# Pipelined attention tail: transposes, normalisation, output projection and gated residual worked in pairs of token chunks

A Trainium2 kernel in raw Bass, reviewed for correctness before it was run.

## The reference

~~~python
import numpy as np
import jax
import jax.numpy as jnp
def _softmax(x, axis=-1):
    return jax.nn.softmax(x, axis=axis)
def _gelu(x):
    return jax.nn.gelu(x, approximate=True)
def _silu(x):
    return jax.nn.silu(x)
def _sigmoid(x):
    return jax.nn.sigmoid(x)
def _layernorm(x, axis=-1, eps=1e-05):
    m = jnp.mean(x, axis=axis, keepdims=True)
    v = jnp.var(x, axis=axis, keepdims=True)
    return (x - m) / jnp.sqrt(v + eps)
def _scatter_add(tgt, idx, src, axis=0):
    return tgt.at[idx].add(src)
def _segment_sum(src, seg, n):
    return jax.ops.segment_sum(src, seg, n)
kernel_name = 'mk_recurrent_d2_jaxref_r8_5a699d'
def setup_inputs(seed: int=0):
    np.random.seed(seed)
    _w = jnp.asarray
    def _L0_attn_setup():
        import math
        import jax, jax.numpy as jnp
        import numpy as np
        B, T, D = (2, 256, 256)
        NH, NKV = (32, 8)
        HD = D // NH
        key = jax.random.key(seed)
        kx, kq, kk, kv, ko = jax.random.split(key, 5)
        s = 1.0 / math.sqrt(D)
        return {'x': jax.random.normal(kx, (B, T, D), dtype=jnp.float32), 'wq': jax.random.normal(kq, (D, NH * HD), dtype=jnp.float32) * s, 'wk': jax.random.normal(kk, (D, NKV * HD), dtype=jnp.float32) * s, 'wv': jax.random.normal(kv, (D, NKV * HD), dtype=jnp.float32) * s, 'wo': jax.random.normal(ko, (NH * HD, D), dtype=jnp.float32) * s}
    _L0_attn_in = _L0_attn_setup()
    def _L0_ffn_setup():
        import jax, jax.numpy as jnp
        import numpy as np
        NUM_EXPERTS = 32
        TOP_K = 4
        HIDDEN = 256
        INTER = 96
        key = jax.random.key(seed)
        k1, k2, k3, k4 = jax.random.split(key, 4)
        hidden_states = jax.random.normal(k1, (4, 64, HIDDEN), dtype=jnp.float32)
        gate = jax.random.normal(k2, (HIDDEN, NUM_EXPERTS), dtype=jnp.float32) * 0.02
        gate_up_proj = jax.random.normal(k3, (NUM_EXPERTS, HIDDEN, 2 * INTER), dtype=jnp.float32) * 0.02
        down_proj = jax.random.normal(k4, (NUM_EXPERTS, INTER, HIDDEN), dtype=jnp.float32) * 0.02
        return {'hidden_states': hidden_states, 'gate': gate, 'gate_up_proj': gate_up_proj, 'down_proj': down_proj}
    _L0_ffn_in = _L0_ffn_setup()
    def _L1_attn_setup():
        import jax, jax.numpy as jnp
        import numpy as np
        NV, NK, DK, DV, KC = (32, 16, 128, 128, 4)
        EPS = 1e-06
        def _silu(x):
            return x * jax.nn.sigmoid(x)
        def _l2norm(x):
            return x * jax.lax.rsqrt(jnp.sum(x * x, axis=-1, keepdims=True) + EPS)
        def _gated_delta_rule(q, k, v, g, beta):
            tm = lambda x: jnp.moveaxis(x, 1, 0)
            B, T, H = (q.shape[0], q.shape[1], q.shape[2])
            S0 = jnp.zeros((B, H, q.shape[-1], v.shape[-1]), q.dtype)
            def step(S, xs):
                qt, kt, vt, gt, bt = xs
                S = S * jnp.exp(gt)[..., None, None]
                kS = jnp.einsum('bhk,bhkv->bhv', kt, S)
                S = S + bt[..., None, None] * kt[..., :, None] * (vt - kS)[..., None, :]
                o = jnp.einsum('bhk,bhkv->bhv', qt, S)
                return (S, o)
            _, o = jax.lax.scan(step, S0, (tm(q), tm(k), tm(v), tm(g), tm(beta)))
            return jnp.moveaxis(o, 0, 1)
        key = jax.random.key(seed)
        ks = jax.random.split(key, 10)
        B, T, D = (2, 512, 256)
        key_dim, value_dim = (NK * DK, NV * DV)
        conv_dim = 2 * key_dim + value_dim
        s = 0.02
        return {'hidden_states': jax.random.normal(ks[0], (B, T, D), jnp.float32), 'W_qkv': jax.random.normal(ks[1], (D, conv_dim), jnp.float32) * s, 'W_z': jax.random.normal(ks[2], (D, value_dim), jnp.float32) * s, 'W_b': jax.random.normal(ks[3], (D, NV), jnp.float32) * s, 'W_a': jax.random.normal(ks[4], (D, NV), jnp.float32) * s, 'conv_w': jax.random.normal(ks[5], (conv_dim, KC), jnp.float32) * 0.2, 'dt_bias': jnp.ones((NV,), jnp.float32), 'A_log': jnp.log(jax.random.uniform(ks[6], (NV,), jnp.float32, 0.5, 16.0)), 'norm_w': jnp.ones((DV,), jnp.float32), 'W_out': jax.random.normal(ks[7], (value_dim, D), jnp.float32) * s}
    _L1_attn_in = _L1_attn_setup()
    def _L1_ffn_setup():
        import jax, jax.numpy as jnp
        import numpy as np
        H = 256
        I = 176
        E = 8
        K = 2
        B, S = (2, 256)
        key = jax.random.key(seed)
        k0, k1, k2, k3, k4 = jax.random.split(key, 5)
        scale = 1.0 / np.sqrt(H)
        x = jax.random.normal(k0, (B, S, H), dtype=jnp.float32)
        Wr = jax.random.normal(k1, (H, E), dtype=jnp.float32) * scale
        Wg = jax.random.normal(k2, (E, H, I), dtype=jnp.float32) * scale
        Wu = jax.random.normal(k3, (E, H, I), dtype=jnp.float32) * scale
        Wd = jax.random.normal(k4, (E, I, H), dtype=jnp.float32) * (1.0 / np.sqrt(I))
        return {'x': x, 'Wr': Wr, 'Wg': Wg, 'Wu': Wu, 'Wd': Wd}
    _L1_ffn_in = _L1_ffn_setup()
    _d = {'L0_attn_x': _L0_attn_in['x'], 'L0_attn_wq': _L0_attn_in['wq'], 'L0_attn_wk': _L0_attn_in['wk'], 'L0_attn_wv': _L0_attn_in['wv'], 'L0_attn_wo': _L0_attn_in['wo'], 'L0_ffn_gate': _L0_ffn_in['gate'], 'L0_ffn_gate_up_proj': _L0_ffn_in['gate_up_proj'], 'L0_ffn_down_proj': _L0_ffn_in['down_proj'], 'L1_attn_W_qkv': _L1_attn_in['W_qkv'], 'L1_attn_W_z': _L1_attn_in['W_z'], 'L1_attn_W_b': _L1_attn_in['W_b'], 'L1_attn_W_a': _L1_attn_in['W_a'], 'L1_attn_conv_w': _L1_attn_in['conv_w'], 'L1_attn_dt_bias': _L1_attn_in['dt_bias'], 'L1_attn_A_log': _L1_attn_in['A_log'], 'L1_attn_norm_w': _L1_attn_in['norm_w'], 'L1_attn_W_out': _L1_attn_in['W_out'], 'L1_ffn_Wr': _L1_ffn_in['Wr'], 'L1_ffn_Wg': _L1_ffn_in['Wg'], 'L1_ffn_Wu': _L1_ffn_in['Wu'], 'L1_ffn_Wd': _L1_ffn_in['Wd']}
    _x0 = _d['L0_attn_x']
    _d['L0_attn_x'] = jax.random.normal(jax.random.fold_in(jax.random.key(seed), 1), (1, 1024, 256), dtype=_x0.dtype)
    del _x0
    return _d
def reference(L0_attn_x, L0_attn_wq, L0_attn_wk, L0_attn_wv, L0_attn_wo, L0_ffn_gate, L0_ffn_gate_up_proj, L0_ffn_down_proj, L1_attn_W_qkv, L1_attn_W_z, L1_attn_W_b, L1_attn_W_a, L1_attn_conv_w, L1_attn_dt_bias, L1_attn_A_log, L1_attn_norm_w, L1_attn_W_out, L1_ffn_Wr, L1_ffn_Wg, L1_ffn_Wu, L1_ffn_Wd):
    def _L0_attn_ref(x, wq, wk, wv, wo):
        import math
        import jax, jax.numpy as jnp
        import numpy as np
        B, T, D = (2, 256, 256)
        NH, NKV = (32, 8)
        HD = D // NH
        bsz, seqlen, _ = x.shape
        q = (x @ wq).reshape(bsz, seqlen, NH, HD).transpose(0, 2, 1, 3)
        k = (x @ wk).reshape(bsz, seqlen, NKV, HD).transpose(0, 2, 1, 3)
        v = (x @ wv).reshape(bsz, seqlen, NKV, HD).transpose(0, 2, 1, 3)
        rep = NH // NKV
        k = jnp.repeat(k, rep, axis=1)
        v = jnp.repeat(v, rep, axis=1)
        att = jnp.einsum('bhqd,bhkd->bhqk', q.astype(jnp.float32), k.astype(jnp.float32)) / math.sqrt(HD)
        mask = jnp.triu(jnp.ones((seqlen, seqlen), dtype=bool), k=1)
        att = jnp.where(mask[None, None, :, :], -jnp.inf, att)
        att = jax.nn.softmax(att, axis=-1)
        y = jnp.einsum('bhqk,bhkd->bhqd', att, v.astype(jnp.float32)).astype(q.dtype)
        y = y.transpose(0, 2, 1, 3).reshape(bsz, seqlen, NH * HD)
        return y @ wo
    def _L0_ffn_ref(hidden_states, gate, gate_up_proj, down_proj):
        import jax, jax.numpy as jnp
        import numpy as np
        NUM_EXPERTS = 32
        TOP_K = 4
        HIDDEN = 256
        INTER = 96
        batch_size = hidden_states.shape[0]
        x = hidden_states.reshape(-1, HIDDEN)
        num_tokens = x.shape[0]
        router_logits = jnp.einsum('TD,DE->TE', x, gate)
        routing_weights = jax.nn.softmax(router_logits.astype(jnp.float32), axis=-1)
        top_k_weights, top_k_indices = jax.lax.top_k(routing_weights, TOP_K)
        top_k_weights = top_k_weights / top_k_weights.sum(axis=-1, keepdims=True)
        top_k_weights = top_k_weights.astype(x.dtype)
        router_weights = jnp.zeros((num_tokens, NUM_EXPERTS), dtype=x.dtype)
        token_indices = jnp.broadcast_to(jnp.arange(num_tokens)[:, None], top_k_indices.shape)
        router_weights = router_weights.at[token_indices, top_k_indices].set(top_k_weights)
        gate_up = jnp.einsum('TD,EDF->TEF', x, gate_up_proj)
        g, u = jnp.split(gate_up, 2, axis=-1)
        gated = u * jax.nn.silu(g)
        next_states = jnp.einsum('TEF,EFD->TED', gated, down_proj)
        next_states = (next_states * router_weights[..., None]).sum(axis=1)
        return next_states.reshape(batch_size, -1, HIDDEN)
    def _L1_attn_ref(hidden_states, W_qkv, W_z, W_b, W_a, conv_w, dt_bias, A_log, norm_w, W_out):
        import jax, jax.numpy as jnp
        import numpy as np
        NV, NK, DK, DV, KC = (32, 16, 128, 128, 4)
        EPS = 1e-06
        def _silu(x):
            return x * jax.nn.sigmoid(x)
        def _l2norm(x):
            return x * jax.lax.rsqrt(jnp.sum(x * x, axis=-1, keepdims=True) + EPS)
        def _gated_delta_rule(q, k, v, g, beta):
            tm = lambda x: jnp.moveaxis(x, 1, 0)
            B, T, H = (q.shape[0], q.shape[1], q.shape[2])
            S0 = jnp.zeros((B, H, q.shape[-1], v.shape[-1]), q.dtype)
            def step(S, xs):
                qt, kt, vt, gt, bt = xs
                S = S * jnp.exp(gt)[..., None, None]
                kS = jnp.einsum('bhk,bhkv->bhv', kt, S)
                S = S + bt[..., None, None] * kt[..., :, None] * (vt - kS)[..., None, :]
                o = jnp.einsum('bhk,bhkv->bhv', qt, S)
                return (S, o)
            _, o = jax.lax.scan(step, S0, (tm(q), tm(k), tm(v), tm(g), tm(beta)))
            return jnp.moveaxis(o, 0, 1)
        B, T, D = hidden_states.shape
        key_dim, value_dim = (NK * DK, NV * DV)
        mixed = hidden_states @ W_qkv
        z = (hidden_states @ W_z).reshape(B, T, NV, DV)
        beta = jax.nn.sigmoid(hidden_states @ W_b)
        a = hidden_states @ W_a
        g = -jnp.exp(A_log) * jax.nn.softplus(a + dt_bias)
        xp = jnp.pad(mixed, ((0, 0), (KC - 1, 0), (0, 0)))
        conv = sum((xp[:, i:i + T, :] * conv_w[:, i] for i in range(KC)))
        mixed = _silu(conv)
        q, k, v = jnp.split(mixed, [key_dim, 2 * key_dim], axis=-1)
        q = q.reshape(B, T, NK, DK)
        k = k.reshape(B, T, NK, DK)
        v = v.reshape(B, T, NV, DV)
        rep = NV // NK
        q = jnp.repeat(q, rep, axis=2)
        k = jnp.repeat(k, rep, axis=2)
        q = _l2norm(q) * DK ** (-0.5)
        k = _l2norm(k)
        o = _gated_delta_rule(q, k, v, g, beta)
        var = jnp.mean(o * o, axis=-1, keepdims=True)
        o = o * jax.lax.rsqrt(var + 1e-06) * norm_w * _silu(z)
        return o.reshape(B, T, value_dim) @ W_out
    def _L1_ffn_ref(x, Wr, Wg, Wu, Wd):
        import jax, jax.numpy as jnp
        import numpy as np
        H = 256
        I = 176
        E = 8
        K = 2
        B, S = (2, 256)
        router_logits = jnp.einsum('bsh,he->bse', x, Wr)
        probs = jax.nn.softmax(router_logits.astype(jnp.float32), axis=-1)
        topk_w, topk_idx = jax.lax.top_k(probs, K)
        topk_w = topk_w / jnp.sum(topk_w, axis=-1, keepdims=True)
        onehot = jax.nn.one_hot(topk_idx, E, dtype=topk_w.dtype)
        combine = jnp.einsum('bsk,bske->bse', topk_w, onehot)
        g = jnp.einsum('bsh,ehi->besi', x, Wg)
        u = jnp.einsum('bsh,ehi->besi', x, Wu)
        h = jax.nn.silu(g) * u
        y = jnp.einsum('besi,eih->besh', h, Wd)
        out = jnp.einsum('bse,besh->bsh', combine.astype(x.dtype), y)
        return out
    x = L0_attn_x
    xn = _layernorm(x, axis=-1)
    s = _L0_attn_ref(xn, L0_attn_wq, L0_attn_wk, L0_attn_wv, L0_attn_wo)
    g = _silu(_L0_ffn_ref(xn, L0_ffn_gate, L0_ffn_gate_up_proj, L0_ffn_down_proj))
    x = x + s * g
    xn = _layernorm(x, axis=-1)
    s = _L1_attn_ref(xn, L1_attn_W_qkv, L1_attn_W_z, L1_attn_W_b, L1_attn_W_a, L1_attn_conv_w, L1_attn_dt_bias, L1_attn_A_log, L1_attn_norm_w, L1_attn_W_out)
    g = _silu(_L1_ffn_ref(xn, L1_ffn_Wr, L1_ffn_Wg, L1_ffn_Wu, L1_ffn_Wd))
    x = x + s * g
    return x
_drawn_inputs = setup_inputs
def setup_inputs(seed=0):
    import zlib
    import numpy as np
    out = dict(_drawn_inputs(seed))
    spreads = {'L1_attn_dt_bias': (1.0, 0.6), 'L1_attn_norm_w': (1.0, 0.6)}
    factors = {'L0_attn_wq': 8.0,
     'L0_attn_wk': 8.0,
     'L0_attn_wv': 8.0,
     'L0_attn_wo': 8.0,
     'L0_ffn_gate': 8.0,
     'L0_ffn_gate_up_proj': 8.0,
     'L0_ffn_down_proj': 8.0,
     'L1_attn_W_qkv': 4.528,
     'L1_attn_W_z': 4.567,
     'L1_attn_W_b': 8.0,
     'L1_attn_W_a': 8.0,
     'L1_attn_conv_w': 4.551,
     'L1_attn_A_log': 8.0,
     'L1_attn_W_out': 4.544,
     'L1_ffn_Wr': 5.241,
     'L1_ffn_Wg': 4.948,
     'L1_ffn_Wu': 4.63,
     'L1_ffn_Wd': 4.614}
    for name, (base, spread) in spreads.items():
        noise = np.random.default_rng([zlib.crc32(name.encode()), seed]).standard_normal(out[name].shape)
        drawn = base * np.exp(spread * noise) if base else spread * noise
        out[name] = jnp.asarray(drawn.astype(out[name].dtype))
    for name, factor in factors.items():
        out[name] = (out[name] * factor).astype(out[name].dtype)
    return out
~~~

## The kernel before

This version passed the check below.

Parts that the change does not touch are left out, as marked.

~~~python
from contextlib import ExitStack
import numpy as np
import concourse.bass as bass
from concourse import mybir
ALU = mybir.AluOpType
ACT = mybir.ActivationFunctionType
AX = mybir.AxisListType
F32 = mybir.dt.float32
BF16 = mybir.dt.bfloat16
I32 = mybir.dt.int32
U32 = mybir.dt.uint32
P = 128
T, D = 1024, 256
NC = T // P
KT = D // P
HALF = 512
NH, NKV, HD = 32, 8, 8
REP = NH // NKV
E0, TOP0, F0 = 32, 4, 96
G0 = 4
TILES_MAX = TOP0 * T // (TOP0 * P) - 1
SLOTS = 2 * E0 * P
E1, TOP1, F1 = 8, 2, 176
TILES1 = E1 * F1 // P
ESEL = 32
NV, NK, DK = 32, 16, 128
TAPS = 4
LEVELS = 7
UNITS = 2 * NC
NEG = -1e30
PAIRS = [(0, 0), (0, 1), (0, 2), (1, 0), (1, 1), (2, 0)]
QROWS = HD * len(PAIRS)
STACK_DMAS = len(PAIRS) + 3
SCALE = float(HD) ** -0.5
LN_EPS = 1e-5
# ... lines 36 to 105 left out
def build(nc, x, w_attn, w_o, gate0, gu0, down0, w_conv, w_tap, w_z, w_out, w_ba, dt_bias, a_log, norm_w,
          router1, gu1, down1, out):
    with ExitStack() as ctx:
        m = Memory()
        def sb(name, shape, dt=F32):
            return ctx.enter_context(nc.sbuf_tensor(name, shape, dt))
        m.ps = ctx.enter_context(nc.psum_tensor("ps", [P, 8, HALF], F32))
        m.s_cleared = ctx.enter_context(nc.semaphore("stacks_cleared"))
        m.k_ones = ctx.enter_context(nc.sbuf_tensor("k_ones", [P, 1], F32))
        m.scratch_q = nc.dram_tensor("scratch_q", [3, NH * HD, T], BF16).ap()
        m.scratch_k = nc.dram_tensor("scratch_k", [3, NKV * HD, T], BF16).ap()
# ... lines 117 to 133 left out
        with ExitStack() as l0:
            def sb0(name, shape, dt=F32):
                return l0.enter_context(nc.sbuf_tensor(name, shape, dt))
# ... lines 137 to 146 left out
            m.s_stack = [l0.enter_context(nc.semaphore(f"stack_loaded_{g}")) for g in range(4)]
            m.s_rows = l0.enter_context(nc.semaphore("down_rows_laid"))
            m.s_zeroed = l0.enter_context(nc.semaphore("slots_zeroed"))
            m.s_mst = l0.enter_context(nc.semaphore("m_stored"))
            m.s_mld = [l0.enter_context(nc.semaphore(f"m_stacked_{n}")) for n in range(2)]
            m.s_ystored = [l0.enter_context(nc.semaphore(f"slot_outputs_stored_{b}")) for b in range(2)]
            m.down_rows = nc.dram_tensor("scratch_down", [E0, F0, D], F32).ap()
            m.slots_x = nc.dram_tensor("scratch_slots_x", [SLOTS, D], F32).ap()
            m.slots_y = nc.dram_tensor("scratch_slots_y", [SLOTS, D], F32).ap()
            m.scratch_m = [nc.dram_tensor(f"scratch_m{n}", [3 * heads, T], BF16).ap()
# ... lines 157 to 167 left out
        m.egc_rows = nc.dram_tensor("scratch_egc", [NV + 2, T], F32).ap()
        m.x_rows = nc.dram_tensor("scratch_x", [T, D], F32).ap()
# ... lines 170 to 185 left out
def stage_inputs(nc, m, x, w_attn, w_o, gate0, down0):
    with ExitStack() as ctx:
        def sb(name, shape, dt=F32):
            return ctx.enter_context(nc.sbuf_tensor(name, shape, dt))
        def sem(name):
            return ctx.enter_context(nc.semaphore(name))
        ps = m.ps
        NQ, NKC = NH * HD, NKV * HD
# ... lines 194 to 231 left out
        E_OF, E_NEXT, E_SHIFT, E_THR, E_BASE = range(5)
# ... lines 233 to 238 left out
        def _(sp):
            sp.dma_start(m.x[:], x.rearrange("b (c p) d -> p (b c) d", p=P)).then_inc(in_x, 16)
            sp.dma_start(wa[:, :, 0:NQ + 2 * NKC], w_attn.rearrange("(k p) n -> p k n", p=P)).then_inc(in_w, 16)
            sp.dma_start(wa[:, :, NQ + 2 * NKC:], gate0.rearrange("(k p) n -> p k n", p=P)).then_inc(in_w, 16)
            sp.dma_start(m.w_o[:], w_o.rearrange("(k p) n -> p k n", p=P)).then_inc(in_wo, 16)
            sp.wait_ge(s_clear, 1)
            for i in range(SLOTS // T):
                sp.dma_start(m.slots_x[T * i:T * (i + 1), :].rearrange("(p a) d -> p (a d)", p=P),
                             m.yacc[:].rearrange("p c d -> p (c d)")).then_inc(m.s_zeroed, 16)
            for k in range(KT):
                sp.wait_ge(s_parts, k + 1)
# ... lines 250 to 260 left out
        def _(pool):
            step = Chain(pool, s_pool)
            g = nc.gpsimd
            def select(ap, op, base, pattern, cm, fill):
                step.link(g.affine_select(out=ap, in_=ap, compare_op=op, fill=fill, base=base,
                                          pattern=pattern, channel_multiplier=cm))
            g.memset(m.yacc[:], 0.0).then_inc(s_clear, 1)
            step(g.memset(m.minus_half[:], -0.5))
            step(g.memset(m.plus_half[:], 0.5))
            step.link(g.memset(m.ident[:], 0.0))
            select(m.ident[:], ALU.not_equal, 0, [[-1, P]], 1, 1.0)
            g.tensor_copy(m.identb[:], m.ident[:]).then_inc(s_ident, 1)
            step.link(g.memset(m.vaug[:], 0.0))
            g.memset(m.vaug[:, :, :, HD:HD + 1], 1.0).then_inc(s_vzero, 1)
# ... lines 275 to 407 left out
        def _(act):
            for k in range(KT):
                act.wait_ge(s_tr, k + 1)
                nc.scalar.copy(m.xnT[:, k, :], ps[:, 2 * k:2 * k + 2, :].rearrange("p b n -> p (b n)")).then_inc(s_xnT, 1)
            for n in range(3):
                rows, src, parts = split_of(n)
                act.wait_ge(s_proj, n + 1)
                nc.scalar.copy(parts[0], src).then_inc(s_split, 1)
            act.wait_ge(s_top, 1)
            nc.scalar.activation(m.wsel[:], m.wsel[:], ACT.Exp).then_inc(s_exp, 1)
STEPS = 2 * E0 // G0
GROUP_OPS = 22
FIRST_OP = 60
EARLY = 6
def first_op(g):
    return FIRST_OP + g * 7 + (g + 3) // 4
def stage_maxima_and_moe0(nc, m, gu0):
    OPS = NKV * GROUP_OPS
    M_STEP = 13
    M_OP = EARLY * GROUP_OPS + 2
    assert first_op(STEPS) == OPS and first_op(M_STEP) >= M_OP
    with ExitStack() as ctx:
        def sb(name, shape, dt=F32):
            return ctx.enter_context(nc.sbuf_tensor(name, shape, dt))
        def sem(name):
            return ctx.enter_context(nc.semaphore(name))
# ... lines 434 to 466 left out
        def _(sp):
# ... lines 468 to 499 left out
            for g in range(2, STEPS // 2):
# ... lines 501 to 506 left out
                if g == 2:
                    sp.wait_ge(s_sc, (NKV - 5) * GROUP_OPS + 1)
                    load_stacks(sp, m, NKV - 1)
            with sp.Fori(0, STEPS // 4) as j:
# ... lines 511 to 522 left out
        def _(pool):
# ... lines 524 to 526 left out
            for c in range(NC):
# ... lines 528 to 530 left out
                if c == 3:
                    for group in range(3, 5):
                        pool_clear_stacks(g, m, group)
            for group in range(5, NKV):
                pool_clear_stacks(g, m, group)
            step.link(g.memset(m.lmask[:], 1.0))
# ... lines 537 to 544 left out
        def _(pe):
# ... lines 546 to 582 left out
            def turn(g, h):
# ... lines 584 to 587 left out
                for k in range(KT):
                    for t in range(2):
                        mm = pe.transpose(ps[:, 0, (2 * k + t) * P:(2 * k + t + 1) * P], xg[:, g % 2, 2 * h + t, k * P:(k + 1) * P], m.ident[:])
                mm.then_inc(s_t, 1)
            def turn_m(late, h, count):
# ... lines 593 to 595 left out
                for c in range(4):
                    mm = pe.transpose(ps[0:3 * nh, 0, c * P:(c + 1) * P], m3_of(late)[:, 4 * h + c, :], m.ident[:])
                mm.then_inc(s_t, 1)
            def gate_up(g, which, half):
# ... lines 600 to 653 left out
        def _(act):
            def copy_turned(g, h):
                act.wait_ge(s_t, turn_count(g, h) + 1)
                if h == 0 and g > 1:
                    act.wait_ge(s_gu, 2 * (g - 2) + 2)
                nc.scalar.copy(xgT[:, g % 2, :, 2 * h * P:2 * (h + 1) * P], ps[:, 0, :].rearrange("p (k n) -> p k n", k=KT)).then_inc(s_xt, 1)
            def copy_m(late, h, count):
                act.wait_ge(s_t, count + 1)
                rows = 3 * (NH - REP * EARLY) if late else 3 * REP * EARLY
                nc.scalar.copy(mT[late][:, h * HALF:(h + 1) * HALF], ps[0:rows, 0, :]).then_inc(s_xt, 1)
            def copy_output(g, h):
                act.wait_ge(s_d, 2 * g + h + 1)
                if h == 0 and g > 1:
                    act.wait_ge(m.s_ystored[g % 2], 16 * (g // 2))
                nc.scalar.copy(ys[:, g % 2, 2 * h:2 * h + 2, :], ps[:, 1, :].rearrange("p (t d) -> p t d", d=D)).then_inc(s_yc, 1)
            copy_turned(0, 0)
            copy_turned(0, 1)
# ... lines 671 to 699 left out
        def _(dve):
            step = Chain(dve, s_dve)
            def maximum(n):
# ... lines 703 to 705 left out
                if op == 0:
                    dst, src = m.mpart[:, 0, h0:h0 + REP], ps[:, b, :].rearrange("p (h n) -> p h n", n=P)
                elif op == 1:
                    dst, src = m.mpart[:, 1, h0:h0 + REP], ps[:, b:b + 2, :].rearrange("p b (h n) -> p (b h) n", h=2)
                elif op < 6:
                    qt, h = op // 2 + 1, 2 * (op % 2)
                    dst, src = m.mpart[:, qt, h0 + h:h0 + h + 2], ps[:, b:b + 2, 0:(qt + 1) * P]
                else:
                    qt, h = divmod(op - 6, REP)
                    qt += 4
                    dst, src = m.mpart[:, qt, h0 + h:h0 + h + 1], ps[:, b:b + 2, :].rearrange("p b n -> p (b n)")[:, 0:(qt + 1) * P]
                dve.wait_ge(s_sc, n + 1)
                dve.tensor_reduce(dst, src, AX.X, ALU.max).then_inc(s_max, 1)
            def split_m(late):
                lo, hi = (REP * EARLY, NH) if late else (0, REP * EARLY)
# ... lines 721 to 726 left out
                    step.link(dve.tensor_copy(part_b[:, :, part, :], neg))
                    step.link(dve.tensor_copy(part_f[:, :, part, :], part_b[:, :, part, :]))
                    if part < 2:
                        step.link(dve.tensor_tensor(neg, neg, part_f[:, :, part, :], ALU.subtract))
                dve.sem_inc(s_m3, 1)
            def gate(g):
                dve.wait_ge(s_th, g + 1)
                if g:
                    dve.wait_ge(s_h, g)
                dve.scalar_tensor_tensor(out=gs[:], in0=th[:, g % 2, :], scalar=1.0, in1=ps[0:F0, 2, :],
                                         op0=ALU.add, op1=ALU.mult).then_inc(s_gs, 1)
            def hidden(g):
                dve.wait_ge(s_gs, g + 1)
                dve.wait_ge(s_gu, 2 * g + 2)
                if g > 1:
                    dve.wait_ge(s_d, 2 * (g - 2) + 2)
                dve.scalar_tensor_tensor(out=hid[:, g % 2, :], in0=gs[:], scalar=0.5, in1=ps[0:F0, 3, :],
                                         op0=ALU.mult, op1=ALU.mult).then_inc(s_h, 1)
            for n in range(FIRST_OP):
                maximum(n)
            for g in range(STEPS):
                for n in range(first_op(g), first_op(g + 1)):
                    if n == first_op(g) + 5:
                        gate(g)
                    if n == first_op(g) + 7:
                        hidden(g)
                    if n == M_OP:
                        split_m(0)
                    maximum(n)
                if first_op(g + 1) - first_op(g) < 8:
                    hidden(g)
            split_m(1)
def stage_attention(nc, m):
    with ExitStack() as ctx:
        def sb(name, shape, dt=F32):
            return ctx.enter_context(nc.sbuf_tensor(name, shape, dt))
        def sem(name):
            return ctx.enter_context(nc.semaphore(name))
        ps = m.ps
        m.oT = sb("oT", [P, NKV, T])
        vst = sb("v_stage", [P, NC, 32])
        pr = sb("probs", [P, 2, REP, T])
        w_yn = m.xn
        inv = sb("inv_sum", [P, NC, NH])
        yT = m.xnT
        tanh_y = m.oT[:, 0:2, :].rearrange("p g (c d) -> p (g c) d", d=D)
        got = m.rows_out
        s_got, s_mix = [sem(f"token_outputs_in_{b}") for b in range(2)], sem("outputs_mixed")
        s_v, s_sc, s_pr, s_pv, s_o = sem("v_staged"), sem("scores_made"), sem("probs_made"), sem("pv_made"), sem("o_copied")
        s_ot, s_inv, s_yn, s_yt, s_yT, s_s, s_dve = (sem("o_transposed"), sem("inv_made"), sem("y_normed"), sem("y_transposed"),
                                              sem("yT_made"), sem("s_made"), sem("dve_steps"))
        block = ctx.enter_context(nc.Block())
        UN = NC * REP
        @block.sync
        def _(sp):
            sp.wait_ge(m.s_mst, 32)
            sp.dma_start(m.qst[QROWS:QROWS + 3, REP * EARLY:, :], m.scratch_m[1].rearrange("(s h) t -> s h t", s=3)).then_inc(m.s_mld[1], 16)
        @block.gpsimd
        def _(pool):
            for b in range(2):
                pool.wait_ge(m.s_ystored[b], 16 * STEPS // 2)
            for c in range(NC):
                if c > 1:
                    pool.wait_ge(s_mix, c - 1)
                for n in range(TOP0):
                    nc.gpsimd.indirect_dma_start(got[:, c % 2, n, :], None, m.slots_y,
                                                 bass.IndirectOffsetOnAxis(ap=m.slot[:, c, n:n + 1], axis=0)).then_inc(s_got[c % 2], 16)
        @block.tensor
        def _(pe):
            def group(i):
                def pv(kt):
                    pe.wait_ge(s_pr, i * UN + REP * (kt + 1) + 3)
                    if kt == 0:
                        pe.wait_ge(s_v, i + 1)
                        pe.wait_ge(s_o, i + 1)
                    for half in range(2):
                        lo = max(kt * P, half * HALF)
                        hi = (half + 1) * HALF
                        if lo >= hi:
                            continue
                        for h in range(REP):
                            mm = pe.matmul(ps[32 * h:32 * h + 32, 6 + half, lo - half * HALF:HALF], vst[:, kt, :],
                                           pr[:, kt % 2, h, lo - kt * P:hi - kt * P], start=kt == 0, stop=kt == 4 * half + 3)
                    mm.then_inc(s_pv, 1)
                for kt in range(NC):
                    cols = T - kt * P
                    for h in range(REP):
                        n = kt * REP + h
                        b0 = 2 * (n % 3)
                        pe.wait_ge(s_pr, i * UN + n + 1)
                        done = 0
                        while done < cols:
                            w = min(HALF, cols - done)
                            mm = pe.matmul(ps[:, b0 + done // HALF, 0:w], m.kst[:, bass.ds(i, 1), kt * P:(kt + 1) * P],
                                           m.qst[:, bass.ds(i * REP + h, 1), kt * P + done:kt * P + done + w],
                                           start=True, stop=done > 0)
                            if done == 0:
                                mm = pe.matmul(ps[:, b0, 0:P], m.identb[:], m.future[:], start=False, stop=True)
                            done += w
                        mm.then_inc(s_sc, 1)
                    if kt:
                        pv(kt - 1)
                pv(NC - 1)
            pe.sem_inc(s_pv, 2)
            pe.wait_ge(m.s_mld[0], 16)
            with pe.Fori(0, EARLY) as i:
                group(i)
            pe.wait_ge(m.s_mld[1], 16)
            with pe.Fori(EARLY, NKV) as i:
                group(i)
            for c in range(NC):
                b0 = 2 * (c % 2)
                if c == 0:
                    pe.wait_ge(s_o, NKV + 1)
                if c >= 2:
                    pe.wait_ge(s_yn, c - 1)
                for g in range(NKV):
                    mm = pe.transpose(ps[:, b0 + g // 4, (g % 4) * P:(g % 4 + 1) * P], m.oT[:, g, c * P:(c + 1) * P], m.ident[:])
                mm.then_inc(s_ot, 1)
            pe.wait_ge(s_yn, NC)
            for k in range(KT):
                for c in range(NC):
                    mm = pe.transpose(ps[:, 4 + 2 * k + c // 4, (c % 4) * P:(c % 4 + 1) * P],
                                      w_yn[:, c, k * P:(k + 1) * P], m.ident[:])
            mm.then_inc(s_yt, 1)
            pe.wait_ge(s_yT, 1)
            for c in range(NC):
                for k in range(KT):
                    mm = pe.matmul(ps[:, c // 2, (c % 2) * D:(c % 2 + 1) * D], yT[:, k, c * P:(c + 1) * P], m.w_o[:, k, :],
                                   start=k == 0, stop=k == KT - 1)
            mm.then_inc(s_s, 1)
        @block.scalar
        def _(act):
            act.sem_inc(s_pr, 3)
            with act.Fori(0, NKV) as i:
                for kt in range(NC):
                    cols = T - kt * P
                    act.wait_ge(s_pv, i * NC + kt + 1)
                    for h in range(REP):
                        n = kt * REP + h
                        act.wait_ge(s_sc, i * UN + n + 1)
                        nc.scalar.activation(pr[:, kt % 2, h, 0:cols],
                                             ps[:, 2 * (n % 3):2 * (n % 3) + 2, :].rearrange("p b n -> p (b n)")[:, 0:cols],
                                             ACT.Exp, scale=SCALE).then_inc(s_pr, 1)
            act.wait_ge(s_yt, 1)
            act.wait_ge(s_mix, NC)
            nc.scalar.copy(yT[:].rearrange("p k t -> p (k t)"), ps[:, 4:8, :].rearrange("p b n -> p (b n)")).then_inc(s_yT, 1)
            nc.scalar.activation(tanh_y, m.yacc[:], ACT.Tanh, scale=0.5).then_inc(s_inv, 1)
        @block.vector
        def _(dve):
            step = Chain(dve, s_dve)
            dve.sem_inc(s_o, 1)
            for i in range(NKV):
                dve.wait_ge(s_pv, i * NC + 2)
                dve.tensor_copy(vst[:], m.vaug[:, i, :, :]).then_inc(s_v, 1)
                dve.wait_ge(s_got[i % 2], 16 * TOP0 * (i // 2 + 1))
                step.link(dve.tensor_scalar(m.yacc[:, i, :], got[:, i % 2, 0, :], m.wsel[:, i, 0:1], None, ALU.mult))
                for n in range(1, TOP0):
                    op = dve.scalar_tensor_tensor(out=m.yacc[:, i, :], in0=got[:, i % 2, n, :], scalar=m.wsel[:, i, n:n + 1],
                                                  in1=m.yacc[:, i, :], op0=ALU.mult, op1=ALU.add)
                    if n < TOP0 - 1:
                        step.link(op)
                op.then_inc(s_mix, 1)
                dve.wait_ge(s_pv, (i + 1) * NC + 2)
                dve.tensor_copy(m.oT[:, i, :], ps[:, 6:8, :].rearrange("p b n -> p (b n)")).then_inc(s_o, 1)
            for c in range(NC):
                dve.wait_ge(s_ot, c + 1)
                src = ps[:, 2 * (c % 2):2 * (c % 2) + 2, :].rearrange("p b (g d) -> p (b g) d", d=32)
                step.link(dve.reciprocal(inv[:, c, :], src[:, :, HD]))
                dve.tensor_tensor(w_yn[:, c, :].rearrange("p (h d) -> p h d", d=HD), src[:, :, 0:HD],
                                  inv[:, c, :].unsqueeze(2).broadcast_to([P, NH, HD]), ALU.mult).then_inc(s_yn, 1)
            dve.wait_ge(s_inv, 1)
            step.link(dve.scalar_tensor_tensor(out=m.yacc[:], in0=tanh_y, scalar=1.0, in1=m.yacc[:], op0=ALU.add, op1=ALU.mult))
            dve.wait_ge(s_s, 1)
            src = ps[:, 0:4, :].rearrange("p b (c d) -> p (b c) d", d=D)
            step.link(dve.scalar_tensor_tensor(out=m.yacc[:], in0=m.yacc[:], scalar=0.5, in1=src, op0=ALU.mult, op1=ALU.mult))
            step.link(dve.tensor_tensor(m.x[:], m.x[:], m.yacc[:], ALU.add))
def stage_store(nc, m, out):
    with ExitStack() as ctx:
        s_out = ctx.enter_context(nc.semaphore("out_stored"))
        block = ctx.enter_context(nc.Block())
        @block.sync
        def _(sp):
            sp.dma_start(out.rearrange("b (c p) d -> p (b c) d", p=P), m.x[:]).then_inc(s_out, 16)
            sp.wait_ge(s_out, 16)
BLK = 16
NB = P // BLK
FIRST = 4
DOUBLINGS = [(lv, e) for lv in range(FIRST, LEVELS) for e in range(2)]
ND = len(DOUBLINGS)
NT = ND - 2
LO, HI = slice(0, P // 2), slice(P // 2, P)
SUBS = 2 * BLK
SUB_BANKS = [(0, (0, 1, 12)), (1, (2, 3, 13, 14)), (2, (4, 5, 6)), (3, (7, 8, 9, 10, 11))]
A1_BANK = 4
MOE_UNITS = 2 * TILES1
CONV_TANH = (6, 9, 11, 14)
def stage_l1(nc, m, router1, w_ba, dt_bias, a_log, norm_w, w_tap, gu1, down1, w_conv, w_z, w_out):
    with ExitStack() as ctx:
        def sb(name, shape, dt=F32):
            return ctx.enter_context(nc.sbuf_tensor(name, shape, dt))
        def sem(name):
            return ctx.enter_context(nc.semaphore(name))
        ps = m.ps
        wc = sb("w_conv_st", [P, KT, 4 * P])
        wz = sb("w_z_st", [P, KT, 2 * P])
        wo = sb("w_out_st", [P, 2, D])
        tap = sb("tap_st", [P, 4, TAPS])
        raw = sb("raw", [P, 4, TAPS - 1 + T])
        cv = sb("conv", [P, 4, T])
        thc = sb("tanh_conv", [P, T])
        egr = sb("decay_rows", [P, 2, T])
        kqe = sb("kq_decayed", [P, 2, 2, T])
        ss = sb("sumsq", [P, 2, NC])
        sse = sb("sumsq_k_eps", [P, NC])
        rn = sb("rsqrt_k", [P, NC])
        rk2 = sb("rsqrt_k_sq", [P, NC])
        irk = sb("norm_k", [P, NC])
        epsq = sb("eps_q", [P, NC])
        NAMES = {n: i for i, n in enumerate(("a1", "etot"))}
        scal = sb("unit_scalars", [P, len(NAMES), 2, NC])
        knat = sb("k_nat", [P, NC, P])
# ... lines 949 to 974 left out
        ro = sb("o_rsqrt", [P, NC, 2])
        oT = m.xn[:].rearrange("p c d -> p (c d)").rearrange("p (e t) -> p e t", e=2)
        y = m.x
        x_in = vnat[:].rearrange("p e c n -> p (e c n)").rearrange("p (c d) -> p c d", d=D)
# ... lines 979 to 1030 left out
        s_vt, s_vn, s_qt, s_q = sem("v_transposed"), sem("v_nat_made"), sem("P_transposed"), sem("Q_begun")
        s_x, s_xt, s_y, s_yt, s_t, s_pt = (sem("X_made"), sem("X_taken"), sem("QX_made"), sem("QX_taken"), sem("Q_transposed"),
                                           sem("P_made"))
        s_ot, s_ote, s_op, s_ya = sem("o_transposed"), sem("oT_made"), sem("out_made"), sem("y_added")
        s_ks, s_r, s_w, s_wa = sem("KS_made"), sem("R_made"), sem("W_made"), sem("W_copied")
        s_su, s_S, s_aw, s_o = sem("S_update"), sem("S_made"), sem("O_made"), sem("O_copied")
        s_zp, s_tz, s_zs, s_oz, s_var, s_rr, s_og = (sem("z_made"), sem("z_tanh"), sem("z_silu"), sem("oz_made"),
                                                     sem("o_var_made"), sem("o_rsqrt_made"), sem("og_made"))
# ... lines 1039 to 1046 left out
        SU_BANK = (2, 0)
# ... lines 1048 to 1055 left out
        def _(sp):
            def decay_rows(pair):
                sp.dma_start(egr[:].rearrange("p e t -> p (e t)"), pair.rearrange("h t -> (h t)").unsqueeze(0).broadcast_to([P, 2 * T])
                             ).then_inc(s_egr, 16)
            sp.dma_start(wr[:, :, 0:E1], router1.rearrange("(k p) n -> p k n", p=P)).then_inc(in_r, 16)
# ... lines 1061 to 1078 left out
            with sp.Fori(0, NK) as i:
# ... lines 1080 to 1086 left out
                decay_rows(m.egc_rows[bass.ds(2 * i + 2, 2), :])
            sp.wait_ge(s_o, NK * NC + 1)
            sp.dma_start(x_in, m.x_rows.rearrange("(c p) d -> p c d", p=P)).then_inc(s_xin, 16)
        @block.tensor
        def _(pe):
# ... lines 1092 to 1101 left out
            def turn_kq(r, j, base=6):
# ... lines 1103 to 1107 left out
                for q in range(4):
                    c = 4 * (j % 2) + q
                    mm = pe.transpose(ps[:, base + j % 2, q * P:(q + 1) * P], cv[:, 1 - j // 2, c * P:(c + 1) * P], m.ident[:])
                mm.then_inc(s_kqt, 1)
            def turn_v(e, bank):
                for c in range(NC):
                    mm = pe.transpose(ps[:, bank + c // 4, (c % 4) * P:(c % 4 + 1) * P], cv[:, 2 + e, c * P:(c + 1) * P], m.ident[:])
                mm.then_inc(s_vt, 1)
            def turn_outputs(i, n):
# ... lines 1117 to 1119 left out
                for c in range(4):
                    mm = pe.transpose(ps[:, n, c * P:(c + 1) * P], o[:, 4 * half + c, e, :], m.ident[:])
                mm.then_inc(s_ot, 1)
            def project_out(i, n):
# ... lines 1124 to 1127 left out
                for c in (2 * n, 2 * n + 1):
                    for e in range(2):
                        mm = pe.matmul(ps[:, n, (c % 2) * D:(c % 2 + 1) * D], oT[:, e, c * P:(c + 1) * P], wo[:, e, :],
                                       start=e == 0, stop=e == 1)
                mm.then_inc(s_op, 1)
# ... lines 1133 to 1143 left out
            def moe_gate_up(u):
                half, b = u // TILES1, u % 2
                cols = slice(half * HALF, (half + 1) * HALF)
                pe.wait_ge(s_wgu[b], 16 * (u // 2 + 1))
                if u >= 2:
# ... lines 1149 to 1154 left out
                if u == 0:
                    pe.wait_ge(s_w3, 1)
                    for c in range(NC):
                        mm = pe.transpose(ps[0:3 * ESEL, 2 + c // 4, (c % 4) * P:(c % 4 + 1) * P], w3f[:, c, :], m.ident[:])
                    mm.then_inc(s_wt, 1)
                if u >= 1:
# ... lines 1161 to 1220 left out
            with pe.Fori(0, NK) as i:
                pe.wait_ge(s_gm, i + 1)
                for b in range(4):
                    if b == 2:
                        pe.wait_ge(s_yc, 2)
                    if b == 3:
                        pe.wait_ge(s_o, i * NC + 1)
                    pe.matmul(ps[:, b, :], m.after[:], chunks(gm_q[:, b // 2, 4 * (b % 2):4 * (b % 2) + 4, :]),
                              start=True, stop=False)
# ... lines 1230 to 1232 left out
                pe.wait_ge(s_zs, i * NC + 1)
                pe.wait_ge(s_o, i * NC + 1)
                pe.wait_ge(s_acc, i * 16 + 16)
                for b in range(4):
# ... lines 1237 to 1272 left out
                for lv in range(FIRST, LEVELS - 1):
                    s = 1 << lv
                    n0 = 2 * (lv - FIRST)
                    for e in range(2):
                        if lv > FIRST:
                            pe.wait_ge(s_yt, i * NT + n0 + e - 1)
                        for c in range(NC):
                            dst = ps[:, e, c * 64:(c + 1) * 64].rearrange("p (b s) -> p b s", s=s)
# ... lines 1281 to 1291 left out
                    for e in range(2):
                        pe.wait_ge(s_yt, i * NT + n0 + e + 1)
                        for c in range(NC):
                            mm = pe.transpose(ps[:, 2 + 2 * e + c // 4, (c % 4) * P:(c % 4 + 1) * P], gm_q[:, e, c, :], m.ident[:])
                        mm.then_inc(s_t, 1)
                for e in range(2):
                    pe.wait_ge(s_yt, i * NT + NT + e - 1)
                    pe.sem_inc(s_passed, 1)
                    for c in range(NC):
# ... lines 1301 to 1314 left out
                for c in range(NC):
                    bank = 3 + c % 2
                    if c:
# ... lines 1318 to 1321 left out
                        if c > 1:
                            pe.wait_ge(s_o, i * NC + c)
                        for e in range(2):
                            pe.matmul(ps[:, bank, e * P:(e + 1) * P], kqe[:, e, 0, c * P:(c + 1) * P], st[:, e, :], start=e == 0, stop=False)
# ... lines 1326 to 1346 left out
                    mm.then_inc(s_aw, 1)
            pe.wait_ge(s_o, NK * NC + 1)
            for n in range(4):
                turn_outputs(NK, n)
# ... lines 1351 to 1353 left out
        def _(act):
            def copy_raw(r, n):
# ... lines 1356 to 1361 left out
                at = TAPS - 1 + (n % 2) * HALF
                nc.scalar.copy(raw[:, n // 2, at:at + HALF], ps[:, 6 + n % 2, :]).then_inc(s_raw, 1)
            def tanh_conv(r, t):
                act.wait_ge(s_conv, r * 4 + t + 1)
# ... lines 1366 to 1368 left out
            def copy_knat(r, h, base=6):
                act.wait_ge(s_kqt, r * 4 + h + 1)
                if not isinstance(r, int) and h == 0:
                    act.wait_ge(s_ke, r * 2)
                nc.scalar.copy(knat[:, 4 * h:4 * h + 4, :], ps[:, base + h, :].rearrange("p (c n) -> p c n", n=P)).then_inc(s_kn, 1)
            def sum_square(r, n, c, base=6):
                if not isinstance(r, int) and c == 0:
# ... lines 1376 to 1381 left out
            def variance(i, c):
                act.wait_ge(s_o, i * NC + c + 2)
                for e in range(2):
                    nc.scalar.activation(osq[:], o[:, c, e, :], ACT.Square, accum_out=var[:, c, e:e + 1]).then_inc(s_var, 1)
# ... lines 1386 to 1395 left out
            def copy_moe(half):
                act.wait_ge(s_dn, TILES1 * (half + 1))
                nc.scalar.copy(m.yacc[:, 4 * half:4 * half + 4, :].rearrange("p c d -> p (c d)"), two_banks(2 * half)).then_inc(s_yc, 1)
            for k in range(KT):
                act.wait_ge(s_tr, k + 1)
                nc.scalar.copy(m.xnT[:, k, :], two_banks(2 + 2 * k)).then_inc(s_xnT, 1)
            act.wait_ge(s_ab, 1)
            nc.scalar.activation(m.beta[:, 0:NV, :], m.beta[:, 0:NV, :], ACT.Exp, scale=-1.0).then_inc(s_eab, 1)
# ... lines 1404 to 1410 left out
            act.wait_ge(s_wt, 1)
            nc.scalar.copy(wT3[0:3 * ESEL, :], two_banks(2)[0:3 * ESEL, :]).then_inc(s_wT3, 1)
            for u in range(MOE_UNITS):
                act.wait_ge(s_gp, u + 1)
# ... lines 1415 to 1417 left out
                if u == 4:
                    act.wait_ge(s_gc, 1)
                    for n, src in enumerate((ps[:, 2, 0:NV * NC], ps[:, 2, NV * NC:], ps[:, 3, 0:NV * NC])):
                        nc.scalar.activation(m.eg[:, n, 0:NV, :].rearrange("p h c -> p (h c)"), src, ACT.Exp).then_inc(s_eg, 1)
                if u == 6:
                    act.wait_ge(s_egt, 1)
                    nc.scalar.copy(egT.rearrange("p n q -> p (n q)"), ps[:, 3, NV * NC:]).then_inc(s_egT, 1)
                    act.wait_ge(s_egT, 1)
                    rows = m.egc_rows.rearrange("h (c p) -> (h c) p", p=P)
# ... lines 1427 to 1439 left out
            with act.Fori(0, NK) as i:
# ... lines 1441 to 1447 left out
                for q in range(4):
                    rows = slice(32 * q, 32 * q + 32)
                    nc.scalar.copy(u32[rows].rearrange("p u t i -> p u (t i)"), uu[rows, :, rows]).then_inc(s_u32, 1)
                act.wait_ge(s_rk, i * 5 + 1)
                act.wait_ge(s_ch, i * SUBS)
                nc.scalar.copy(a1b[:].rearrange("p u i -> p (u i)"), ps[:, A1_BANK, 0:UNITS * BLK]).then_inc(s_u32, 1)
                act.wait_ge(s_irk, i + 1)
                for e in range(2):
# ... lines 1456 to 1461 left out
                for e in range(2):
                    act.wait_ge(s_qt, i * 2 + e + 1)
                    nc.scalar.copy(chunks(gm_q[:, e]), two_banks(2 * e)).then_inc(s_q, 1)
                    copy_raw(i + 1, 4 + e)
                tanh_conv(i + 1, 0)
                for n, (lv, e) in enumerate(DOUBLINGS[:NT]):
# ... lines 1468 to 1471 left out
                    act.wait_ge(s_t, i * NT + n + 1)
                    nc.scalar.copy(chunks(e_p[:, e]), two_banks(2 + 2 * e)).then_inc(s_pt, 1)
                tanh_z(i, 0)
                for e in range(2):
# ... lines 1476 to 1478 left out
                for c in range(NC):
                    act.wait_ge(s_w, i * NC + c + 1)
                    nc.scalar.copy(wsb[:].rearrange("p e n -> p (e n)"), ps[:, 1, 0:2 * P]).then_inc(s_wa, 1)
                    if c < NC - 1:
                        tanh_z(i, c + 1)
# ... lines 1484 to 1495 left out
            for n in range(4):
                turn_out(NK, n)
            nc.scalar.activation(zs[:], m.yacc[:], ACT.Tanh, scale=0.5).then_inc(s_tz, 1)
        @block.gpsimd
        def _(pool):
# ... lines 1501 to 1575 left out
            with pool.Fori(0, NK) as i:
# ... lines 1577 to 1583 left out
                g.tensor_tensor(a1d[:], a1.unsqueeze(2).broadcast_to([P, UNITS, BLK]),
                                eye1[:].unsqueeze(1).broadcast_to([P, UNITS, BLK]), ALU.mult).then_inc(s_hm, 1)
                pool.wait_ge(s_o, i * NC + 1)
                pool.wait_ge(s_kn, i * 2 + 2)
                passed()
# ... lines 1589 to 1621 left out
        def _(dve):
# ... lines 1623 to 1751 left out
            with dve.Fori(0, NK) as i:
# ... lines 1753 to 1800 left out
                for lv in range(FIRST, LEVELS - 1):
# ... lines 1802 to 1808 left out
                    for e in range(2):
                        dve.wait_ge(s_y, i * ND + n0 + e + 1)
                        dst = gm_q[:, e, :, :].rearrange("p c (b t s) -> p c b t s", t=2, s=s)[:, :, :, 0, :]
                        dve.tensor_tensor(dst, dst, ps[:, e, :].rearrange("p (c b s) -> p c b s", c=NC, s=s), ALU.subtract).then_inc(s_yt, 1)
                    more(3)
                for e in range(2):
# ... lines 1815 to 1818 left out
                def outputs(c):
                    dve.wait_ge(s_aw, i * NC + c + 1)
                    dve.tensor_copy(o[:, c].rearrange("p e n -> p (e n)"), ps[:, 3 + c % 2, 0:2 * P]).then_inc(s_o, 1)
                for c in range(NC):
                    if c:
# ... lines 1824 to 1856 left out
def kernel(**inputs):
# ... lines 1858 to 1884 left out
    for name, v in packed.items():
        v = _np.ascontiguousarray(v)
        arrays[f"in_{name}"] = v
        args.append(nc.dram_tensor(f"in_{name}", v.shape, _mybir.dt.from_np(v.dtype), kind="ExternalInput").ap())
    args.append(nc.dram_tensor("out_0", (1, 1024, 256), _mybir.dt.float32, kind="ExternalOutput").ap())
# ... lines 1890 to 1898 left out
~~~

## The change

The tail of `stage_attention` ran in whole phases: all output transposes together with their normalisations, all `yT` transposes, one large copy, all projections, then the gating over the full tile. The change cuts it into four pairs of token chunks. The PE interleaves `turn_o`, `turn_y` and `project_y` over rotating PSUM banks, ScalarE copies one pair of `yT` at a time, and VectorE mixes each pair into `m.x`, the first two while later pairs can still be being transposed. The tanh of the MoE output moves into the spent `probs` buffer, so it no longer has to wait for `m.oT` to be free and can run ahead of the `yT` copies.

~~~diff
--- before.py
+++ after.py
@@ -768,14 +768,15 @@
         pr = sb("probs", [P, 2, REP, T])
         w_yn = m.xn
         inv = sb("inv_sum", [P, NC, NH])
         yT = m.xnT
-        tanh_y = m.oT[:, 0:2, :].rearrange("p g (c d) -> p (g c) d", d=D)
+        tanh_y = pr[:].rearrange("p b h t -> p (b h t)")[:, 0:NC * D].rearrange("p (c d) -> p c d", d=D)
         got = m.rows_out
         s_got, s_mix = [sem(f"token_outputs_in_{b}") for b in range(2)], sem("outputs_mixed")
         s_v, s_sc, s_pr, s_pv, s_o = sem("v_staged"), sem("scores_made"), sem("probs_made"), sem("pv_made"), sem("o_copied")
         s_ot, s_inv, s_yn, s_yt, s_yT, s_s, s_dve = (sem("o_transposed"), sem("inv_made"), sem("y_normed"), sem("y_transposed"),
                                               sem("yT_made"), sem("s_made"), sem("dve_steps"))
+        s_mixed = sem("pair_mixed")
         block = ctx.enter_context(nc.Block())
         UN = NC * REP
         @block.sync
         def _(sp):
@@ -833,29 +834,41 @@
                 group(i)
             pe.wait_ge(m.s_mld[1], 16)
             with pe.Fori(EARLY, NKV) as i:
                 group(i)
-            for c in range(NC):
+            def turn_o(c):
                 b0 = 2 * (c % 2)
-                if c == 0:
-                    pe.wait_ge(s_o, NKV + 1)
                 if c >= 2:
                     pe.wait_ge(s_yn, c - 1)
                 for g in range(NKV):
                     mm = pe.transpose(ps[:, b0 + g // 4, (g % 4) * P:(g % 4 + 1) * P], m.oT[:, g, c * P:(c + 1) * P], m.ident[:])
                 mm.then_inc(s_ot, 1)
-            pe.wait_ge(s_yn, NC)
-            for k in range(KT):
-                for c in range(NC):
-                    mm = pe.transpose(ps[:, 4 + 2 * k + c // 4, (c % 4) * P:(c % 4 + 1) * P],
-                                      w_yn[:, c, k * P:(k + 1) * P], m.ident[:])
-            mm.then_inc(s_yt, 1)
-            pe.wait_ge(s_yT, 1)
-            for c in range(NC):
+            def turn_y(n):
+                pe.wait_ge(s_yn, 2 * n + 2)
+                if n >= 2:
+                    pe.wait_ge(s_yT, n - 1)
                 for k in range(KT):
-                    mm = pe.matmul(ps[:, c // 2, (c % 2) * D:(c % 2 + 1) * D], yT[:, k, c * P:(c + 1) * P], m.w_o[:, k, :],
-                                   start=k == 0, stop=k == KT - 1)
-            mm.then_inc(s_s, 1)
+                    for c in (2 * n, 2 * n + 1):
+                        mm = pe.transpose(ps[:, 4 + n % 2, (2 * k + c % 2) * P:(2 * k + c % 2 + 1) * P], w_yn[:, c, k * P:(k + 1) * P], m.ident[:])
+                mm.then_inc(s_yt, 1)
+            def project_y(n):
+                pe.wait_ge(s_yT, n + 1)
+                if n >= 2:
+                    pe.wait_ge(s_mixed, n - 1)
+                for c in (2 * n, 2 * n + 1):
+                    for k in range(KT):
+                        mm = pe.matmul(ps[:, 6 + n % 2, (c % 2) * D:(c % 2 + 1) * D], yT[:, k, c * P:(c + 1) * P], m.w_o[:, k, :],
+                                       start=k == 0, stop=k == KT - 1)
+                mm.then_inc(s_s, 1)
+            pe.wait_ge(s_o, NKV + 1)
+            for n in range(NC // 2 + 2):
+                if n < NC // 2:
+                    turn_o(2 * n)
+                    turn_o(2 * n + 1)
+                if 1 <= n <= NC // 2:
+                    turn_y(n - 1)
+                if n >= 2:
+                    project_y(n - 2)
         @block.scalar
         def _(act):
             act.sem_inc(s_pr, 3)
             with act.Fori(0, NKV) as i:
@@ -867,12 +880,14 @@
                         act.wait_ge(s_sc, i * UN + n + 1)
                         nc.scalar.activation(pr[:, kt % 2, h, 0:cols],
                                              ps[:, 2 * (n % 3):2 * (n % 3) + 2, :].rearrange("p b n -> p (b n)")[:, 0:cols],
                                              ACT.Exp, scale=SCALE).then_inc(s_pr, 1)
-            act.wait_ge(s_yt, 1)
             act.wait_ge(s_mix, NC)
-            nc.scalar.copy(yT[:].rearrange("p k t -> p (k t)"), ps[:, 4:8, :].rearrange("p b n -> p (b n)")).then_inc(s_yT, 1)
             nc.scalar.activation(tanh_y, m.yacc[:], ACT.Tanh, scale=0.5).then_inc(s_inv, 1)
+            for n in range(NC // 2):
+                act.wait_ge(s_yt, n + 1)
+                nc.scalar.copy(yT[:, :, 2 * n * P:(2 * n + 2) * P],
+                               ps[:, 4 + n % 2, :].rearrange("p (k t) -> p k t", k=KT)).then_inc(s_yT, 1)
         @block.vector
         def _(dve):
             step = Chain(dve, s_dve)
             dve.sem_inc(s_o, 1)
@@ -888,20 +903,34 @@
                         step.link(op)
                 op.then_inc(s_mix, 1)
                 dve.wait_ge(s_pv, (i + 1) * NC + 2)
                 dve.tensor_copy(m.oT[:, i, :], ps[:, 6:8, :].rearrange("p b n -> p (b n)")).then_inc(s_o, 1)
-            for c in range(NC):
+            def normalise(c):
                 dve.wait_ge(s_ot, c + 1)
                 src = ps[:, 2 * (c % 2):2 * (c % 2) + 2, :].rearrange("p b (g d) -> p (b g) d", d=32)
                 step.link(dve.reciprocal(inv[:, c, :], src[:, :, HD]))
                 dve.tensor_tensor(w_yn[:, c, :].rearrange("p (h d) -> p h d", d=HD), src[:, :, 0:HD],
                                   inv[:, c, :].unsqueeze(2).broadcast_to([P, NH, HD]), ALU.mult).then_inc(s_yn, 1)
-            dve.wait_ge(s_inv, 1)
-            step.link(dve.scalar_tensor_tensor(out=m.yacc[:], in0=tanh_y, scalar=1.0, in1=m.yacc[:], op0=ALU.add, op1=ALU.mult))
-            dve.wait_ge(s_s, 1)
-            src = ps[:, 0:4, :].rearrange("p b (c d) -> p (b c) d", d=D)
-            step.link(dve.scalar_tensor_tensor(out=m.yacc[:], in0=m.yacc[:], scalar=0.5, in1=src, op0=ALU.mult, op1=ALU.mult))
-            step.link(dve.tensor_tensor(m.x[:], m.x[:], m.yacc[:], ALU.add))
+            def mix(n):
+                pair = slice(2 * n, 2 * n + 2)
+                step.link(dve.scalar_tensor_tensor(out=m.yacc[:, pair], in0=tanh_y[:, pair], scalar=1.0, in1=m.yacc[:, pair],
+                                                   op0=ALU.add, op1=ALU.mult))
+                dve.wait_ge(s_s, n + 1)
+                dve.scalar_tensor_tensor(out=m.yacc[:, pair], in0=m.yacc[:, pair], scalar=0.5,
+                                         in1=ps[:, 6 + n % 2, :].rearrange("p (c d) -> p c d", d=D), op0=ALU.mult, op1=ALU.mult
+                                         ).then_inc(s_mixed, 1)
+                dve.wait_ge(s_mixed, n + 1)
+                step.link(dve.tensor_tensor(m.x[:, pair], m.x[:, pair], m.yacc[:, pair], ALU.add))
+            for c in range(NC):
+                normalise(c)
+                if c == 0:
+                    dve.wait_ge(s_inv, 1)
+                if c == 5:
+                    mix(0)
+                if c == 7:
+                    mix(1)
+            mix(2)
+            mix(3)
 def stage_store(nc, m, out):
     with ExitStack() as ctx:
         s_out = ctx.enter_context(nc.semaphore("out_stored"))
         block = ctx.enter_context(nc.Block())
~~~

## The check

The check is the build for the chip, then a run in the instruction-level simulator with its race detector on. The run must end, and the outputs must be finite and agree with the reference within bounds. The ways it can end:

A. it passes
B. a data race: two accesses to the same memory (SBUF, PSUM or DRAM) that nothing orders, a PSUM bank conflict among them
C. a semaphore race: a wait that different increments can meet, or an increment or clear that is not ordered with a wait and can change what the wait sees
D. deadlock or hang: instructions wait on each other for ever, whether the build finds the cycle, the simulator stops, or the run times out
E. NaN or inf turns up in an output or on the way
F. wrong values: finite, but they differ from the reference by more than the check allows
G. a read of memory that was never written or still holds another tile's data, or an access out of bounds
H. the build refuses the kernel: no space, an operand or instruction that the hardware rules do not allow, or a check of the builder such as low-precision accumulation
I. the chip stops the program with an error

## The review, before the run

**Most at risk: the new home of `tanh_y`.** It is now the first `NC * D` = 2048 fp32 of flattened `pr`. One (b, h) row is T = 1024, so it covers `pr[:, 0, 0:2, :]`: probability buffer 0, heads 0 and 1.

ScalarE writes it. The earlier readers of those bytes are the PE's `pv(kt)` matmuls with even `kt`. The last is `pv(6)` of group 7, which reads `pr[:, 0, h, 0:256]` for h = 0..3 (lo = 768, hi = 1024). It overlaps the tanh output at flat columns 0:256 and 1024:1280.

What ScalarE has waited for when it reaches the tanh:
- `act.wait_ge(s_pv, i * NC + kt + 1)` at i = 7, kt = 7 asks for 64. `s_pv` starts at 2, so this means 62 `pv` calls, ending with `pv(5)` of group 7. `pv(6)` would need 65.
- `act.wait_ge(s_sc, ...)` for the last exp asks for 256. The PE issues the four kt = 7 scores before `pv(kt - 1)`, so this precedes `pv(6)`.
- `act.wait_ge(s_mix, NC)` asks for 8. VectorE posts the eighth in trip 7 after waiting only `s_pv >= 7*8 + 2`, which is the end of group 6. Its wait for `(i + 1) * NC + 2` comes after that post. The gathers feeding it depend on `s_mix` and the slot stores, not on group 7.

Nothing covers `pv(6)`. The old code had `act.wait_ge(s_yt, 1)` ahead of the tanh, which ordered it after the whole attention loop. That wait now sits below the tanh, inside the copy loop.

The window is real. Score 31 needs only exp 28, and the PE then starts `pv(6)`: four fp32 matmuls of 256 columns. ScalarE has three 128-column exps left and then the tanh. The write can land while heads 0 and 1 are being read, giving a write-after-read race on SBUF. Besides the report, it could put tanh values in place of probabilities.

**Checked and found safe**
- Banks 0–3: `turn_o(c)` waits `s_yn >= c - 1`, so `normalise(c - 2)` has finished reading. `pv(7)` has already waited for every exp.
- Banks 4 and 5: `turn_y(n)` for n ≥ 2 waits `s_yT >= n - 1`, which is copy n - 2 of the same bank.
- Banks 6 and 7: the first use follows `pe.wait_ge(s_o, NKV + 1)`. Reuse waits `s_mixed >= n - 1`, which is mix n - 2.
- Accumulation: each chunk's k = 0, 1 pair closes before the next `start` in that bank.
- `w_yn`: `turn_y(n)` waits `s_yn >= 2 * n + 2`, so both chunks are written.
- `m.yacc`: the tanh reads it after `s_mix` 8; `mix` overwrites it only after `s_inv`.
- `m.oT`: `turn_o` only reads it, and tanh no longer overwrites it.
- Layout: column `(2k + c%2) * P` matches the copy's `(k t)` view with t = 256; `project_y` matches the `(c d)` view.
- Progress: `mix(0)` follows `normalise(5)`. `project_y(0)` needs `s_yT` 1, which needs `s_yn` 2. `project_y(1)` needs `s_yT` 2 from `s_yn` 4. `turn_y(3)` needs `s_yn` 8, after `mix(0)` and `normalise(7)`. There is no cycle.
- Totals: `s_yt`, `s_yT`, `s_s` and `s_mixed` each reach 4; each has one producing engine.
- The same-engine yacc dependency in `mix` is closed by `dve.wait_ge(s_mixed, n + 1)`.
- Numerics: the same operations in the same order per element.

**Least trusted:** the tanh written into `pr` behind `act.wait_ge(s_mix, NC)` alone.

Chances: A 6%, B 85%, C 2%, D 2%, E 0.5%, F 3%, G 0.5%, H 0.5%, I 0.5%.

Forecast: B.

## The result

The version failed with a data race.

~~~text
RaceCondition: Single-core race (core 0)
WRITE(probs) without proper synchronization with prior op READ(probs) which is PE instruction #2161, but this WRITE is only synchronized with PE instructions through #2160.
Prior Instruction I-4240 :  PE Matmult wait:S[probs_made]>=R[PE_tmp_4229] out=[dt.float32@ps_set+3840:[[4096, 32], [1, 256]]] in=[dt.float32@probs_set:[[8192, 128], [1, 256]], dt.float32@v_stage_set+192:[[256, 128], [1, 32]]] start_tensor_calc=False stop_tensor_calc=False tile_size=(128, 32) tile_position=(0, 0) 
Current Instruction I-4535 : ACT Activation wait:S[outputs_mixed]>=8 out=[dt.float32@probs_set:[[8192, 128], [1, 2048]]] in=[dt.float32@yacc_set:[[2048, 128], [1, 2048]], 0, 0.5, 0] func=ActivationFunctionType.Tanh  update:S[inv_made]++1
~~~

## The repair

A later version passed the same check. Against the failing version:

~~~diff
--- before.py
+++ after.py
@@ -876,18 +876,19 @@
                     cols = T - kt * P
                     act.wait_ge(s_pv, i * NC + kt + 1)
                     for h in range(REP):
                         n = kt * REP + h
                         act.wait_ge(s_sc, i * UN + n + 1)
                         nc.scalar.activation(pr[:, kt % 2, h, 0:cols],
                                              ps[:, 2 * (n % 3):2 * (n % 3) + 2, :].rearrange("p b n -> p (b n)")[:, 0:cols],
                                              ACT.Exp, scale=SCALE).then_inc(s_pr, 1)
             act.wait_ge(s_mix, NC)
+            act.wait_ge(s_pv, NKV * NC + 1)
             nc.scalar.activation(tanh_y, m.yacc[:], ACT.Tanh, scale=0.5).then_inc(s_inv, 1)
             for n in range(NC // 2):
                 act.wait_ge(s_yt, n + 1)
                 nc.scalar.copy(yT[:, :, 2 * n * P:(2 * n + 2) * P],
                                ps[:, 4 + n % 2, :].rearrange("p (k t) -> p k t", k=KT)).then_inc(s_yT, 1)
         @block.vector
         def _(dve):
             step = Chain(dve, s_dve)
             dve.sem_inc(s_o, 1)
~~~

## Why

**The fault.** The change moved the tanh output into the probability buffer and, in the same step, moved ScalarE's only wait on the end of the attention loop to below the tanh.

The new view is `tanh_y = pr[:].rearrange("p b h t -> p (b h t)")[:, 0:NC * D]`. That is 2048 fp32, or `pr[:, 0, 0:2, :]`: probability buffer 0, heads 0 and 1. PE reads those bytes in every `pv(kt)` with even `kt`. The last such read is `pv(6)` of the last group, i = 7.

`s_pv` starts at 2 (`pe.sem_inc(s_pv, 2)`) and gains 1 per `pv` call. It therefore reaches 2 + 7·8 + 7 = 65 when `pv(6)` of group 7 is done. Before the tanh, ScalarE has passed these waits:

- `act.wait_ge(s_pv, i * NC + kt + 1)` at i = 7, kt = 7 asks for 64, which ends with `pv(5)`.
- `act.wait_ge(s_sc, i * UN + n + 1)` asks at most for 256, the last score. PE makes the four scores of kt = 7 before it calls `pv(kt - 1)`, so this ends just before `pv(6)`.
- `act.wait_ge(s_mix, NC)` asks for VectorE's eighth mix. In trip 7 VectorE posts it after `dve.wait_ge(s_pv, i * NC + 2)`, that is 58, the end of group 6.

None of them reaches 65. The old code ran `act.wait_ge(s_yt, 1)` first, and that count is posted only after the whole attention loop. The change put it inside the copy loop, after the tanh.

**The message.** The prior read has output offset 3840 = 7·512 + 256, so bank 7, column 256. Its stationary offset is 192 = 6·32, so `vst[:, 6, :]`. Its moving operand starts at `probs` offset 0 and is 256 wide. This is `pv(6)`, head 0.

For kt = 6 the first half is skipped (768 ≥ 512), so head 0 of the second half is the first matmul after the last score. That fits "only synchronized with PE instructions through #2160" against #2161: the `s_sc` wait covers everything up to the matmul just before. The printed line gives no loop trip. Group 7 follows from the counts, since earlier groups are covered by the wait for 64.

**The repair.** The one added line is `act.wait_ge(s_pv, NKV * NC + 1)`, exactly 65. The increment sits on the last matmul of `pv(6)`, after heads 0 and 1, and the Trainium skill's "TensorE: Matmul & The Clock Gate" page says matmuls complete in program order. Both reads are thus finished before the write.

Waiting for 66 is not needed, because `pv(7)` reads buffer 1, which the tanh does not touch. The wait cannot block for ever: `pv(6)` needs `s_pr` at 255, which exp 27 of the last group brings, and ScalarE has passed that exp.

This is a cure. The order is now carried by a semaphore that the reader itself raises, and the same check passed with nothing else altered. The rest of the change (`turn_o`, `turn_y`, `project_y`, `mix`, `s_mixed`, the new bank rotation) had no part in the failure.

**Not settled.** The report shows missing order. It does not show that the write overlapped the read in time, or that any value came out wrong. Putting the tanh back behind the first `s_yt` wait would restore the order but, read against this code, would deadlock: VectorE waits for `s_inv` right after `normalise(0)`, while the first `s_yt` needs `s_yn` at 2, which needs `normalise(1)`. That variant was not run.

## On a chip

The missing order would exist on a chip too: the Trainium skill's "Trainium Architecture — The Big Picture" page says the engines run in parallel, synchronise only through semaphores, and that unsynced access to the same memory is a real hazard. If PE fell far enough behind, `pv(6)` would multiply tanh values in place of probabilities for heads 0 and 1 of the last group and give wrong results. ScalarE still has up to three exps to run when PE becomes free to start `pv(6)`, so PE may usually win; nothing shown measures that.

## The review in hindsight

The review named the fault, the two instructions and the letter. The deciding step was to turn each wait ahead of the tanh into a last covered `pv` call: "this means 62 `pv` calls, ending with `pv(5)` of group 7. `pv(6)` would need 65." The repair waits for that same 65.

It also closed the two routes that look like cover. The final score comes before `pv(6)` in PE's order, and the eighth `s_mix` is posted before VectorE waits on group 7. Noticing that the old `act.wait_ge(s_yt, 1)` had moved below the tanh showed which order the change had dropped; the earlier tanh also wrote `m.oT`, not `pr`.

One sentence goes further than was worked out: "The window is real." By the review's own count ScalarE has three exps left while PE may start `pv(6)` at once, so heads 0 and 1 may well be read before the tanh begins. The lack of order was proved; an overlap in time was not. The forecast did not depend on it.

The list of things found safe agrees with the repaired version passing with only the one wait added.

## What to carry to other kernels

When a scratch result moves into a buffer that another engine has just been reading, find the last read of those exact bytes and compute the semaphore count that marks its end. Then check that the writer waits for at least that count. When a wait is moved down past other instructions, ask what else it was ordering besides the line it seems to belong to. A loop's own reuse waits trail the reader by design, so reads from the final trips of a double-buffered loop may still be in flight when the producer leaves the loop.
